# A change to a kernel

A Trainium2 kernel in raw Bass. Each change is traced through the code before it is run; then its result is given, and at the end why.

## The inputs

From the reference program:

~~~python
kernel_name = 'mk_hybrid_d2_jaxref_r8_86ac23'
~~~

The reference program's inputs, by name, type and shape:

~~~text
L0_attn_a_x: float32 [4, 512, 128]
L0_attn_a_Wq: float32 [1024, 128]
L0_attn_a_Wk: float32 [1024, 128]
L0_attn_a_Wv: float32 [1024, 128]
L0_attn_a_Wg: float32 [8, 128]
L0_attn_a_bg: float32 [8]
L0_attn_a_Wo: float32 [128, 1024]
L0_attn_a_qk_gain: float32 []
L0_attn_b_norm1_w: float32 [128]
L0_attn_b_norm2_w: float32 [128]
L0_attn_b_g_wq: float32 [128, 128]
L0_attn_b_g_kv_down: float32 [128, 32]
L0_attn_b_g_k_up: float32 [32, 32]
L0_attn_b_g_v_up: float32 [32, 32]
L0_attn_b_g_wo: float32 [128, 128]
L0_attn_b_l_wq: float32 [128, 128]
L0_attn_b_l_wk: float32 [128, 32]
L0_attn_b_l_wv: float32 [128, 32]
L0_attn_b_l_wo: float32 [128, 128]
L0_ffn_wqkv: float32 [2, 128, 1536]
L0_ffn_q_scale: float32 [2, 64]
L0_ffn_k_scale: float32 [2, 64]
L0_ffn_wo: float32 [2, 512, 128]
L0_ffn_ln_g: float32 [2, 128]
L0_ffn_ln_b: float32 [2, 128]
L0_ffn_w1: float32 [2, 128, 682]
L0_ffn_b1: float32 [2, 682]
L0_ffn_w2: float32 [2, 341, 128]
L0_ffn_b2: float32 [2, 128]
L1_attn_a_Wq: float32 [128, 128]
L1_attn_a_Wk: float32 [128, 128]
L1_attn_a_Wv: float32 [128, 128]
L1_attn_a_Wfc: float32 [128, 128]
L1_attn_b_ln_gamma: float32 [128]
L1_attn_b_ln_beta: float32 [128]
L1_attn_b_q_gamma: float32 [64]
L1_attn_b_k_gamma: float32 [64]
L1_attn_b_w_q: float32 [128, 128]
L1_attn_b_w_k: float32 [128, 128]
L1_attn_b_w_v: float32 [128, 128]
L1_attn_b_w_o: float32 [128, 128]
L1_attn_b_b_o: float32 [128]
L1_ffn_Ws: float32 [8, 128]
L1_ffn_bs: float32 [8]
L1_ffn_W1: float32 [8, 128, 128]
L1_ffn_b1: float32 [8, 128]
L1_ffn_W2: float32 [8, 128, 128]
L1_ffn_b2: float32 [8, 128]
~~~

## The kernel

This version passes the check below. Parts that the changes do not touch are left out, as marked.

~~~python
from contextlib import ExitStack
import numpy as np
import concourse.bass as bass
from concourse import mybir
STAGES = 8
ALU = mybir.AluOpType
ACT = mybir.ActivationFunctionType
F32 = mybir.dt.float32
U32 = mybir.dt.uint32
AX = mybir.AxisListType.X
P = 128
PAIR = 8
NP = 2
NB = 4
S = 512
NT = S // P
D = 128
HA, CH = 8, 64
HEADS = NB * HA
HF, DF = 8, 64
# ... lines 21 to 27 left out
HB = NG * NR
LW = 32
E = 8
TT = NB * NT
# ... lines 32 to 62 left out
    both = lambda a: np.concatenate([a, a], 1)
# ... lines 64 to 89 left out
def program(nc, x_in, w_in, c_in, r_in, out, scratch, c_at):
# ... lines 91 to 93 left out
    with ExitStack() as ctx:
        def sb(name, shape, dt=F32):
            return ctx.enter_context(nc.sbuf_tensor(name, shape, dt))
        Wt, Ct, Rt = sb("weights", [P, w_cols]), sb("consts", [P, c_cols]), sb("rows", [P, r_cols])
        def W(name, a=0, b=None):
            at, w = w_at[name]
            return Wt[:, at + a:at + (w if b is None else b)]
        def C(name, a=0, b=None):
            at, w = c_at[name]
            return Ct[:, at + a:at + (w if b is None else b)]
# ... lines 104 to 106 left out
        ident = C("ident")
        ps = ctx.enter_context(nc.psum_tensor("ps", [P, 8, 512], F32))
# ... lines 109 to 111 left out
        X = sb("X", [P, TT, D])
        XB = sb("XB", [P, 2 * NT, D])
        Y = sb("Y", [P, TT, D])
        stats = sb("stats", [P, TT, 6])
        mv = sb("mv", [P, TT, 2])
        rstd = sb("rstd", [P, 80])
        xT = sb("xT", [P, S])
        tabs = sb("tabs", [P, 2, 4, NT * DF])
        arena = sb("arena", [P, 24576])
        taken = [0]
        def carve(n):
            at = taken[0]
            taken[0] += n
            assert taken[0] <= 24576, taken
            return arena[:, at:at + n]
# ... lines 127 to 138 left out
        small = sb("small", [P, 6, 16])
# ... lines 140 to 159 left out
        g_ss = sb("g_ss", [P, 2, 16])
        g_small = sb("g_small", [P, 4, 8])
        g_mn, g_ri, g_rs = g_small[:, 0, :], g_small[:, 1, :], g_small[:, 2:4, :]
        g_rstd = sb("g_rstd", [P, 2, NT])
# ... lines 164 to 177 left out
        b_ri = sb("b_ri", [P, NR, NT, NG])
        b_ms, b_rs = sb("b_ms", [P, NT]), sb("b_rs", [P, 84])
# ... lines 180 to 187 left out
        c_w = carve(384)
        c_sums = sb("c_sums", [P, 2, HB])
        c_nm = sb("c_nm", [P, NT])
        taken[0] = 0
        m_xT, m_qT, m_kT = (carve(2 * 512).rearrange("p (z t) -> p z t", z=2) for _ in range(3))
        m_v = carve(2 * 512).rearrange("p (z j d) -> p z j d", z=2, j=NT)
        m_sq = carve(1024)
# ... lines 195 to 202 stand in the diff
        e_xT = carve(512)
        e_xs = carve(2048).rearrange("p (c t) -> p c t", c=NB)
        e_acc = carve(2048).rearrange("p (i d) -> p i d", i=TT)
        e_h = carve(1024).rearrange("p (z t) -> p z t", z=2)
        e_small = carve(6 * 128).rearrange("p (k i e) -> p k i e", k=6, i=TT)
        e_lg, e_ex, e_pr, e_oh, e_cand, e_pos = (e_small[:, k] for k in range(6))
        e_pre = carve((TT + 1) * E).rearrange("p (i e) -> p i e", e=E)
        e_m = carve(6 * 16).rearrange("p (k i) -> p k i", k=6)
        e_rstd, e_nm = (carve(TT) for _ in range(2))
        e_eo = carve(8)
        e_rt = sb("e_rt", [P, TT], U32)
        e_idx = sb("e_idx", [P, TT], U32)
        names = """lent0 lent1 lent2 lent3 ln_out pow_in pow_out dve_step act_step stage_end
            a_zero a_xT_ps a_xT a_gate_ps a_gate_in a_decay a_gsum a_spans a_gamma a_qk a_sq a_ss a_rn a_qn a_kn a_qt a_qT
            a_kt a_kT a_s a_st a_max a_exp a_raw a_sum a_p a_pt a_pT a_cross a_y a_add a_v a_vin a_wT_ps a_wT a_vo_ps a_vo
# ... lines 218 to 225 stand in the diff
        for stage in ("b_", "c_", "m_"):
            sems.update(zip([n for n in names if n[:2] == stage], [sems[n] for n in lent]))
        s = type("Sems", (), sems)
        batch_go = ctx.enter_context(nc.semaphore("batch_go"))
        batch_done = ctx.enter_context(nc.semaphore("batch_done"))
        batch_seen = ctx.enter_context(nc.semaphore("batch_seen"))
# ... lines 232 to 237 left out
        e_names = """e_b2_rows e_var e_root e_nm e_ln e_xT_ps e_xT_in e_lg_ps e_shift e_expd e_probs e_route e_xsT_ps e_xsT_in
            e_rank_ps e_rank_in e_idx_in e_up e_relu e_down e_acc_in e_tile e_kept e_sent
            e_b2_0 e_b2_1 e_b2_2 e_b2_3 e_back0 e_back1 e_back2 e_back3""".split()
# ... lines 241 to 243 left out
        g_names = """zero ln var root4 yt hin pq pk sqq sqk rk rq ss ka qa root qt kt qin kin s ttr exp pt pin
            v vin vx0 vx1 vx2 vx3 pv os ot oin out add sh h2 hnt hnin gate gin val gelu mid b2 down y dve_step pool_step""".split()
# ... lines 246 to 263 left out
        def need(eng, sem, n):
            if n > 0:
                eng.wait_ge(sem, n)
        @block.tensor
        def _(pe):
            mm, tr = pe.matmul, pe.transpose
            def transposes(bank, src):
                for j in range(NT):
                    last = tr(ps[:, bank, j * P:(j + 1) * P], src(j), ident)
                return last
            def linear_attention():
                def fold_weights(half):
                    for k in range(4):
                        h = 4 * half + k
                        last = tr(ps[:, 3, k * P:(k + 1) * P], W("a_qkv", 2048 + h * P, 2048 + (h + 1) * P), ident)
# ... lines 279 to 281 left out
                    for k in range(4):
                        h = 4 * half + k
                        last = mm(ps[:, 4, k * P:(k + 1) * P], a_wT[:, k, :], W("a_wo", h * P, (h + 1) * P),
# ... lines 285 to 290 left out
                def gates():
                    pe.wait_ge(s.a_xT, NB)
                    for i in range(TT):
                        last = mm(ps[:, 5, i * HA:(i + 1) * HA], a_xT[:, i // NT, i % NT * P:(i % NT + 1) * P], W("a_wg"),
                                  start=True, stop=True)
                    last.then_inc(s.a_gate_ps, 1)
                def decays():
                    pe.wait_ge(s.a_decay, 1)
                    for k, name in enumerate(("half0", "ones", "cross")):
                        last = mm(ps[:, 5, P * k + P:P * k + 2 * P], C(name), a_gate, start=True, stop=True)
                    last.then_inc(s.a_gsum, 1)
                def project_qk(n):
# ... lines 303 to 305 left out
                    both = W("a_qkv", 0, 2048).rearrange("p (c n) -> p c n", c=2)[:, :, h * P:(h + 1) * P]
# ... lines 307 to 353 left out
                def mix(n):
# ... lines 355 to 360 left out
                    for i in range(NT):
                        for j in range(i, NT):
                            last = mm(ps[:, 6, j * P:(j + 1) * P], a_mt[:, n % 2, i, (j - i) * P:(j - i + 1) * P],
                                      a_v[:, n % 4, i, :], start=h == i == j == 0, stop=h == HA - 1,
                                      skip_group_check=True)
# ... lines 366 to 394 left out
            def prepare(k, i):
# ... lines 396 to 406 left out
                elif i == 2 and glob:
                    pe.wait_ge(s.b_hT, k + 1)
                    need(pe, s.b_kT_in, k)
                    mm(ps[0:32, lo + 1, :], W("b_down"), xT[:, :], start=True, stop=True).then_inc(s.b_lat_ps, 1)
# ... lines 411 to 432 left out
            def windows(F):
                n0, m0 = TILES * F, GROUPS * F
                pe.wait_ge(gs.zero, F + 1)
                def scores(n, t):
# ... lines 437 to 442 left out
                    for i in range(4):
                        for hf in range(2):
                            rows = slice(64 * hf, 64 * hf + 64)
# ... lines 446 to 506 left out
                def turn_out(n):
                    N = n0 + n
                    pe.wait_ge(gs.os, N + 1)
                    pe.wait_ge(gs.vin, n0 + tiles_by(n + 3))
                    need(pe, gs.add, N)
                    for c in range(4):
                        last = tr(ps[:, 2, c * P:(c + 1) * P], g_os[:, c * P:(c + 1) * P], ident)
                    last.then_inc(gs.ot, 1)
# ... lines 515 to 586 left out
            def small_heads():
                unit = lambda U: (U // NR, U % NR, U < 16)
                def scores(U, j, gp):
# ... lines 590 to 596 left out
                    for hh in range(2):
                        rows = slice(64 * gp + 32 * hh, 64 * gp + 32 * hh + 32)
# ... lines 599 to 601 left out
                def values(U, j):
# ... lines 603 to 608 left out
                    for g in range(NG):
                        rows = slice(32 * g, 32 * g + 32)
# ... lines 611 to 642 left out
            def head_attention():
                def project(u):
# ... lines 645 to 648 left out
                    mm(ps[:, u % 2, 0:384], c_xT[:, z % 2, j * P:(j + 1) * P], c_w, start=True, stop=True)\
                        .then_inc(s.c_qkv, 1)
                def sum_products(u):
                    pe.wait_ge(s.c_prod, u + 1)
                    need(pe, s.c_shift, u - 1)
                    for d in range(HD):
                        last = mm(ps[:, 2 + u % 2, 0:256], ident, c_prod[:, u % 2, d, :], start=d == 0, stop=d == HD - 1)
# ... lines 656 to 660 left out
                def rows_out(z):
                    pe.wait_ge(s.c_os, NT * z + NT)
                    need(pe, s.c_oT, z)
                    transposes(5, lambda j: c_os[:, z % 2, j, :]).then_inc(s.c_oT_ps, 1)
                    pe.wait_ge(s.c_oT, z + 1)
                    need(pe, s.c_add, z)
                    for j in range(NT):
                        last = mm(ps[:, 6, j * P:(j + 1) * P], c_oT[:, j * P:(j + 1) * P], W("c_fc"),
                                  start=True, stop=True)
                    last.then_inc(s.c_out, 1)
                for t in range(-3, TT + 3):
# ... lines 672 to 678 left out
                    if t >= 6 and (t - 6) % NT == 0:
                        rows_out((t - 6) // NT)
            def full_attention():
                def turn_x(z):
                    pe.wait_ge(gs.ln, 5 * NB + z + 1)
                    need(pe, s.m_vin, z)
                    transposes(7, lambda j: Y[:, NT * z + j, :]).then_inc(s.m_xT_ps, 1)
                def project_qk(z):
                    pe.wait_ge(s.m_xT, z + 1)
                    need(pe, s.m_qT, z)
                    need(pe, s.m_kT, z)
                    for c in range(2):
                        for j in range(NT):
                            last = mm(ps[:, 5 + c, j * P:(j + 1) * P], m_xT[:, z % 2, j * P:(j + 1) * P],
                                      W("d_qkv", 128 * c, 128 * c + 128), start=True, stop=True)
                    last.then_inc(s.m_qk, 1)
                def project_v(z):
                    need(pe, s.m_vin, z)
                    for j in range(NT):
                        last = mm(ps[:, 7, j * P:(j + 1) * P], m_xT[:, z % 2, j * P:(j + 1) * P],
                                  W("d_qkv", 2 * P, 3 * P), start=True, stop=True)
                    last.then_inc(s.m_v, 1)
                def turn_qk(z):
                    pe.wait_ge(s.m_norm, z + 1)
                    transposes(5, lambda j: m_qn[:, j, :]).then_inc(s.m_tq, 1)
                    transposes(6, lambda j: m_kn[:, j, :]).then_inc(s.m_tk, 1)
                def scores(n):
                    z, i = n // NT, n % NT
                    pe.wait_ge(s.m_qT, z + 1)
                    pe.wait_ge(s.m_kT, z + 1)
                    need(pe, s.m_exp, n)
                    for h in range(2):
                        rows = slice(DF * h, DF * h + DF)
                        last = mm(ps[:, h, :], m_qT[rows, z % 2, i * P:(i + 1) * P], m_kT[rows, z % 2, :],
                                  start=True, stop=True)
                    last.then_inc(s.m_s, 1)
                def turn_probs(n):
                    pe.wait_ge(s.m_exp, n + 1)
                    need(pe, s.m_pT_a, n)
                    need(pe, s.m_pT_b, n)
                    for h in range(2):
                        for j in range(NT):
                            last = tr(ps[:, 2 + h, j * P:(j + 1) * P], m_p[:, n % 2, h, j * P:(j + 1) * P], ident)
                    last.then_inc(s.m_tp, 1)
                def values(n):
                    z = n // NT
                    pe.wait_ge(s.m_pT_a, n + 1)
# ... lines 726 to 752 stand in the diff
                        turn_x((t + 5) // NT)
                    if before_batch(t, 4):
                        project_qk((t + 4) // NT)
                    if before_batch(t, 2):
                        project_v((t + 2) // NT)
                    if rows_at(t - 1):
                        values(t - 1)
            def experts(k):
# ... lines 761 to 765 left out
                def logits(c):
# ... lines 767 to 770 left out
                    for j in range(NT):
                        last = mm(ps[:, 2, E * j:E * j + E], e_xT[:, j * P:(j + 1) * P], W("e_ws"), start=True, stop=True)
# ... lines 773 to 777 left out
                def ranks(c):
# ... lines 779 to 781 left out
                    mm(ps[:, 2, 64:96], C("before"), oh, start=True, stop=True)
                    mm(ps[:, 2, 96:128], C("ones"), oh, start=True, stop=True).then_inc(es.e_rank_ps, 1)
                def up(q):
# ... lines 785 to 788 left out
                    mm(ps[:, 4 + q % 2, :], W("e_w1", 128 * e, 128 * e + 128), e_xs[:, c, :],
                       start=True, stop=True).then_inc(es.e_up, 1)
                def down(q):
# ... lines 792 to 794 left out
                    for j in range(NT):
                        last = mm(ps[:, 6 + q % 2, j * P:(j + 1) * P], e_h[:, q % 2, j * P:(j + 1) * P],
                                  W("e_w2", 128 * e, 128 * e + 128), start=True, stop=True)
# ... lines 798 to 854 left out
        def _(act):
            steps_done = Count()
            after = chain(act, s.act_step, steps_done)
            copy = lambda o, i: act.activation(o, i, ACT.Copy)
            def linear_attention():
                def keep_x(z):
                    act.wait_ge(s.a_xT_ps, z + 1)
                    copy(a_xT[:, z, :], ps[:, 7 - z % 2, :]).then_inc(s.a_xT, 1)
# ... lines 863 to 872 left out
                def exps(n):
# ... lines 874 to 876 left out
                    for j in range(NT):
                        last = act.activation(a_e[:, j, :], a_sc[:, j, :], ACT.Exp, bias=nma[:, c + j:c + j + 1],
                                              scale=-1.0, accum_out=rsa[:, c + j:c + j + 1])
# ... lines 880 to 886 left out
                def fold_weights(half):
                    act.wait_ge(s.a_wT_ps, half + 1)
                    need(act, s.a_vo_ps, half)
                    copy(a_wT, ps[:, 3, :].rearrange("p (h d) -> p h d", h=4)).then_inc(s.a_wT, 1)
# ... lines 891 to 893 left out
                def keep_q(n):
                    act.wait_ge(s.a_qt, n + 1)
                    need(act, s.a_st, n - 1)
                    copy(a_qT[:, n % 2, :], ps[:, 2, :]).then_inc(s.a_qT, 1)
                def keep_k(n):
                    act.wait_ge(s.a_kt, n + 1)
                    need(act, s.a_st, n - 1)
                    copy(a_kT[:, n % 2, :], ps[:, 2, :]).then_inc(s.a_kT, 1)
                def squares(n):
                    act.wait_ge(s.a_qk, n + 1)
                    need(act, s.a_ss, n)
                    act.activation(a_sq[:, :, 0:P], ps[:, 0:2, :].rearrange("p b (i d) -> p (b i) d", d=P), ACT.Square,
                                   scale=float(P) ** -0.5)\
                        .then_inc(s.a_sq, 1)
                def keep_probs(n):
                    act.wait_ge(s.a_pt, n + 1)
                    need(act, s.a_y, n - 1)
                    copy(a_mt[:, n % 2, :, 0:P], ps[:, 2, :].rearrange("p (j t) -> p j t", j=NT)).then_inc(s.a_pT, 1)
                def keep_values(n):
                    act.wait_ge(s.a_v, n + 1)
                    need(act, s.a_y, n - 3)
                    copy(a_v[:, n % 4], ps[:, 7, :].rearrange("p (j d) -> p j d", j=NT)).then_inc(s.a_vin, 1)
# ... lines 916 to 940 left out
            def prepare(k, i):
# ... lines 942 to 946 left out
                elif i == 3 and glob:
# ... lines 948 to 950 left out
                    copy(b_latT[0:32, :], ps[0:32, lo + 1, :]).then_inc(s.b_lat_in, 1)
                elif i == 7:
                    act.wait_ge(s.b_ss, k + 1)
                    after(act.activation(b_rs[:, :], b_rs[:, :], ACT.Ln))
                    act.activation(b_rs[:, :], b_rs[:, :], ACT.Exp, scale=-0.5).then_inc(s.b_rn, 1)
                elif i == 13:
                    act.wait_ge(s.b_tps, k + 1)
                    copy(b_qT[:, k % 2], ps[:, lo, :]).then_inc(s.b_qT_in, 1)
            def windows(F):
# ... lines 960 to 967 left out
                def keep_values(n):
# ... lines 969 to 973 left out
                    copy(g_v[:, j, :], ps[:, 2, :]).then_inc(gs.vin, 1)
                def keep_qk(n):
# ... lines 976 to 978 left out
                    copy(g_qT, ps[:, 6, :].rearrange("p (c t) -> p c t", c=4)).then_inc(gs.qin, 1)
# ... lines 980 to 982 left out
                def keep_out(n):
# ... lines 984 to 986 left out
                    copy(g_oT, ps[:, 2, :].rearrange("p (c t) -> p c t", c=4)).then_inc(gs.oin, 1)
# ... lines 988 to 1002 left out
                def keep_h(g):
# ... lines 1004 to 1006 left out
                    copy(g_hT[64:128, g % 2, 1:S], ps[64:128, 3, 0:S - 1]).then_inc(gs.hin, 1)
                def keep_hn(g):
# ... lines 1009 to 1011 left out
                    act.activation(g_hnT, ps[:, 7, :], ACT.Identity, scale=W("f_cols", 8 * l, 8 * l + 1),
                                   bias=W("f_cols", 8 * l + 1, 8 * l + 2)).then_inc(gs.hnin, 1)
# ... lines 1014 to 1052 left out
            def small_heads():
                def finish(U, j):
                    k = (U - 5) // NR
                    if U % NR == 1 and 0 <= k < 2 * NB and j == 2:
                        act.wait_ge(s.b_oT_ps, k + 1)
                        copy(b_oT, ps[:, 7, :]).then_inc(s.b_oT_in, 1)
                for U in range(34):
                    k, glob = U // NR, U < 16
                    for j in range(NT):
                        if U < 32:
                            for gp in range(2):
# ... lines 1064 to 1068 left out
                                act.activation(b_p[:, U % 2, 2 * gp:2 * gp + 2, at:at + n], ps[:, b:b + 2, 0:n],
                                               ACT.Exp, scale=float(HD) ** -0.5).then_inc(s.b_exp, 1)
# ... lines 1071 to 1073 left out
            def head_attention():
                def norm_out(z):
                    act.wait_ge(s.c_nm, z + 1)
                    for j in range(NT):
                        last = act.activation(Y[:, NT * z + j, :], X[:, NT * z + j, :], ACT.Identity,
                                              scale=g_rstd[:, 0, j:j + 1], bias=c_nm[:, j:j + 1])
                    last.then_inc(gs.ln, 1)
                def keep_kv(u):
                    act.wait_ge(s.c_qkv, u + 1)
                    need(act, s.c_mix, u - 3)
                    copy(c_kv[:, u % 4, :], ps[:, u % 2, 128:384]).then_inc(s.c_kv, 1)
                def exps(u):
                    act.wait_ge(s.c_shift, u + 1)
                    act.activation(c_e[:, u % 2], c_e[:, u % 2], ACT.Exp, scale=float(HD) ** -0.5).then_inc(s.c_exp, 1)
                copy(c_w[:, 0:256].rearrange("p (b d h) -> p b d h", b=2, h=HB),
                     W("c_qkv", 0, 256).rearrange("p (b h d) -> p b d h", b=2, h=HB))
                copy(c_w[:, 256:384], W("c_qkv", 256, 384)).then_inc(s.c_w, 1)
                for t in range(-4, TT + 3):
                    z = (t + 4) // NT
                    if (t + 4) % NT == 0 and z < NB:
                        norm_out(z)
                    z = (t + 3) // NT
                    if (t + 3) % NT == 0 and 0 <= z < NB:
                        act.wait_ge(s.c_xT_ps, z + 1)
                        need(act, s.c_qkv, NT * (z - 1))
                        copy(c_xT[:, z % 2, :], ps[:, 4, :]).then_inc(s.c_xT, 1)
                    if 0 <= t + 1 < TT:
                        keep_kv(t + 1)
                    if t >= 6 and (t - 6) % NT == 0:
# ... lines 1103 to 1105 left out
                        copy(c_oT, ps[:, 5, :]).then_inc(s.c_oT, 1)
                    if 0 <= t - 1 < TT:
                        exps(t - 1)
            def full_attention():
                scale = float(DF) ** -0.5
                def keep_x(z):
                    act.wait_ge(s.m_xT_ps, z + 1)
                    need(act, s.m_v, z - 1)
                    act.activation(m_xT[:, z % 2, :], ps[:, 7, :], ACT.Identity, scale=W("d_cols", 0, 1),
                                   bias=W("d_cols", 1, 2)).then_inc(s.m_xT, 1)
                def squares(z):
                    act.wait_ge(s.m_qk, z + 1)
                    need(act, s.m_ss, z)
                    act.activation(m_sq.rearrange("p (b n) -> p b n", b=2), ps[:, 5:7, :], ACT.Square)\
                        .then_inc(s.m_sq, 1)
                def keep_values(z):
                    act.wait_ge(s.m_v, z + 1)
                    need(act, s.m_pv, NT * (z - 1))
                    copy(m_v[:, z % 2], ps[:, 7, :].rearrange("p (j d) -> p j d", j=NT)).then_inc(s.m_vin, 1)
                def keep_q(z):
                    act.wait_ge(s.m_tq, z + 1)
                    need(act, s.m_s, NT * (z - 1))
                    act.activation(m_qT[:, z % 2, :], ps[:, 5, :], ACT.Copy, scale=W("d_cols", 2, 3)).then_inc(s.m_qT, 1)
                def exps(n):
# ... lines 1130 to 1148 stand in the diff
                    if rows_at(t - 1):
                        keep_probs(t - 1)
                    if rows_at(t):
                        exps(t)
                    if before_batch(t, 1):
                        keep_q((t + 1) // NT)
                    if before_batch(t, 5):
# ... lines 1156 to 1160 left out
            def experts(k):
                b, n = NB * k, E * NB
                def norm(c):
                    act.wait_ge(es.e_nm, b + c + 1)
                    for i in range(NT * c, NT * c + NT):
                        last = act.activation(e_xl[:, i, :], X[:, i, :], ACT.Identity,
                                              scale=e_rstd[:, i:i + 1], bias=e_nm[:, i:i + 1])
                    last.then_inc(es.e_ln, 1)
                def keep_xT(c):
                    act.wait_ge(es.e_xT_ps, b + c + 1)
                    need(act, es.e_lg_ps, b + c)
                    copy(e_xT[:, :], ps[:, 0, :]).then_inc(es.e_xT_in, 1)
# ... lines 1173 to 1176 left out
                def keep_routed(c):
                    act.wait_ge(es.e_xsT_ps, b + c + 1)
                    copy(e_xs[:, c, :], ps[:, 1, :]).then_inc(es.e_xsT_in, 1)
# ... lines 1180 to 1187 left out
                for q in range(n):
# ... lines 1189 to 1192 left out
                    act.activation(e_h[:, q % 2, :], ps[:, 4 + q % 2, :], ACT.Relu, bias=W("e_b1", q % E, q % E + 1))\
# ... lines 1194 to 1242 left out
        def _(dve):
# ... lines 1244 to 1248 left out
            tt, ts, stt = dve.tensor_tensor, dve.tensor_scalar, dve.scalar_tensor_tensor
# ... lines 1250 to 1266 left out
            def wide(ap, shape, axis):
                return ap.unsqueeze(axis).broadcast_to(shape)
# ... lines 1269 to 1290 left out
            def linear_attention():
# ... lines 1292 to 1330 left out
                def normalise(n):
# ... lines 1332 to 1338 left out
                    tt(a_kn, view(1), wide(root[:, 1], [P, NT, P], 2), ALU.mult).then_inc(s.a_kn, 1)
# ... lines 1340 to 1362 left out
                def add_rows(z):
                    dve.wait_ge(s.a_y, HA * (z + 1))
                    tt(stream(z), stream(z), ps[:, 6, :].rearrange("p (j d) -> p j d", j=NT), ALU.add)\
                        .then_inc(s.a_add, 1)
# ... lines 1367 to 1403 left out
            def prepare(k, i):
# ... lines 1405 to 1424 left out
                elif i == 6:
# ... lines 1426 to 1428 left out
                    stt(ss, ss, 1.0 / HD, wide(b_ms[:, :], [P, NT, 20], 2), ALU.mult, ALU.add).then_inc(s.b_ss, 1)
# ... lines 1430 to 1455 left out
            def windows(F):
                n0, m0 = TILES * F, GROUPS * F
                heads = lambda t: t.rearrange("p (h d) -> p h d", h=HF)
                def norm_out(n):
                    N = n0 + n
                    dve.wait_ge(gs.pv, N + 1)
                    need(dve, gs.ot, N)
                    tt(heads(g_os), heads(ps[:, 3, :]), wide(g_ri, [P, HF, DF], 2), ALU.mult).then_inc(gs.os, 1)
# ... lines 1464 to 1474 left out
                def rope(src, low, tabs_at, l, j, done):
                    table = lambda i: wide(tabs[:, l, i, j * DF:(j + 1) * DF], [P, HF, DF], 1)
                    tt(heads(low[0]), heads(src), table(tabs_at), ALU.mult)
                    tt(heads(low[1]), heads(src), table(tabs_at + 1), ALU.mult).then_inc(done, 1)
# ... lines 1479 to 1567 left out
            def small_heads():
# ... lines 1569 to 1575 left out
                def finish(U, j):
# ... lines 1577 to 1581 left out
                    if j == 1 and 0 <= V < 32:
# ... lines 1583 to 1589 left out
                        tt(b_os[:, :, :, r, :], o[:, :, :, 0:HD], wide(b_ri[:, r], [P, NT, NG, HD], 3), ALU.mult)\
                            .then_inc(s.b_div, 1)
                    k = (U - 5) // NR
                    if U % NR == 1 and 0 <= k < 2 * NB and j == 3:
                        dve.wait_ge(s.b_out, k + 1)
                        to = stream(k) if k < NB else X[:, NT * (k - NB):NT * (k - NB) + NT, :]
# ... lines 1596 to 1608 left out
            def head_attention():
                heads = lambda ap: ap.rearrange("p (d h) -> p d h", h=HB)
                full = [P, HD, HB, HB]
                def products(u):
                    dve.wait_ge(s.c_kv, u + 1)
                    need(dve, s.c_s, u - 1)
                    tt(c_prod[:, u % 2].rearrange("p d (h t) -> p d h t", h=HB),
                       heads(ps[:, u % 2, 0:128]).unsqueeze(3).broadcast_to(full),
                       heads(c_kv[:, u % 4, 0:128]).unsqueeze(2).broadcast_to(full), ALU.mult).then_inc(s.c_prod, 1)
                def shift(u):
# ... lines 1619 to 1624 left out
                    tt(c_e[:, u % 2], sc, wide(mxa[:, :], [P, HB, HB], 2), ALU.subtract).then_inc(s.c_shift, 1)
# ... lines 1626 to 1631 left out
                def values(u):
# ... lines 1633 to 1639 left out
                    tt(c_os[:, z % 2, j, :].rearrange("p (h d) -> p h d", h=HB), red.rearrange("p (h d) -> p h d", h=HB),
                       wide(c_sums[:, u % 2, :], [P, HB, HD], 2), ALU.mult).then_inc(s.c_os, 1)
                for t in range(-6, TT + 4):
# ... lines 1643 to 1651 left out
                    if z < NB and r == 0:
                        dve.wait_ge(gs.ln, 4 * NB + z)
                        norm_stats(0, X[:, NT * z:NT * z + NT, :])
                        norm_var(0)
                    if z < NB and r == 1:
                        dve.wait_ge(gs.root4, rooted.n)
                        stt(c_nm[:, :], mv[:, 0:NT, 0], -1.0, g_rstd[:, 0, :], ALU.mult, ALU.mult).then_inc(s.c_nm, 1)
                    if t >= 7 and (t - 7) % NT == 0:
                        z = (t - 7) // NT
                        x = X[:, NT * z:NT * z + NT, :]
                        dve.wait_ge(s.c_out, z + 1)
                        tt(x, x, ps[:, 6, :].rearrange("p (j d) -> p j d", j=NT), ALU.add).then_inc(s.c_add, 1)
                dve.wait_ge(s.c_add, NB)
            def full_attention():
                scale = float(DF) ** -0.5
                stream = lambda z: X[:, NT * z:NT * z + NT, :]
                def sums(z):
                    dve.wait_ge(s.m_sq, z + 1)
                    need(dve, s.m_norm, z)
# ... lines 1671 to 1679 stand in the diff
                    ins.then_inc(s.m_norm, 1)
                def keep_k(z):
                    dve.wait_ge(s.m_tk, z + 1)
                    need(dve, s.m_s, NT * (z - 1))
                    ts(m_kT[:, z % 2, :], ps[:, 6, :], W("d_cols", 3, 4), None, ALU.mult).then_inc(s.m_kT, 1)
                def maxima(n):
                    c = 2 * (n % 2)
                    dve.wait_ge(s.m_s, n + 1)
                    need(dve, s.m_exp, n - 1)
                    after(dve.tensor_reduce(mxa[:, c:c + 2], ps[:, 0:2, :], AX, ALU.max))
                    ts(nma[:, c:c + 2], mxa[:, c:c + 2], -scale, None, ALU.mult).then_inc(s.m_max, 1)
                def keep_probs(n):
                    dve.wait_ge(s.m_tp, n + 1)
                    need(dve, s.m_pv, n - 1)
# ... lines 1694 to 1714 stand in the diff
                    if rows_at(t - 2):
                        add_rows(t - 2)
                    if rows_at(t - 1):
                        reciprocals(t - 1)
                        keep_probs(t - 1)
                    if before_batch(t, 9):
                        z = (t + 9) // NT
                        dve.wait_ge(back_sem[z], 16)
                        norm_stats(0, stream(z))
                        norm_var(0, True)
                    if before_batch(t, 8):
                        z = (t + 8) // NT
                        norm_apply(0, Y[:, NT * z:NT * z + NT, :], stream(z), gs.ln)
                    if before_batch(t, 3):
                        sums((t + 3) // NT)
                    if before_batch(t, 2):
# ... lines 1731 to 1738 stand in the diff
                def step(ins):
                    after(ins)
                def four(ap):
                    return ap.unsqueeze(2).broadcast_to([P, NT, E])
                def variance(c):
                    for i in range(NT * c, NT * c + NT):
                        last = dve.bn_stats(stats[:, i, :], X[:, i, :])
# ... lines 1746 to 1751 left out
                def centre(c):
                    at = slice(NT * c, NT * c + NT)
                    dve.wait_ge(es.e_root, b + c + 1)
                    stt(e_nm[:, at], mv[:, at, 0], -1.0, e_rstd[:, at], ALU.mult, ALU.mult).then_inc(es.e_nm, 1)
                def shift(c):
                    at = slice(NT * c, NT * c + NT)
                    dve.wait_ge(es.e_lg_ps, b + c + 1)
                    step(tt(e_lg[:, at, :], ps[:, 2, 0:32].rearrange("p (i e) -> p i e", i=NT),
                            wide(R("bs"), [P, NT, E], 1), ALU.add))
                    step(dve.tensor_reduce(e_m[:, 0, at], e_lg[:, at, :], AX, ALU.max))
                    tt(e_lg[:, at, :], e_lg[:, at, :], four(e_m[:, 0, at]), ALU.subtract).then_inc(es.e_shift, 1)
                def route(c):
                    at = slice(NT * c, NT * c + NT)
# ... lines 1765 to 1771 left out
                    step(tt(cand, cand, wide(C("iota8"), [P, NT, E], 1), ALU.mult))
                    step(dve.tensor_reduce(e_m[:, 4, at], cand, AX, ALU.min))
                    tt(oh, wide(C("iota8"), [P, NT, E], 1), four(e_m[:, 4, at]), ALU.is_equal)
# ... lines 1775 to 1784 left out
                def places_of_all():
# ... lines 1786 to 1788 left out
                    step(tt(e_pos, e_pos, wide(e_eo, [P, TT, E], 1), ALU.add))
# ... lines 1790 to 1792 left out
                def unit(q):
# ... lines 1794 to 1799 left out
                    for j in range(NT):
                        i = NT * c + j
                        ins = stt(e_acc[:, i, :], ps[:, 6 + q % 2, j * P:(j + 1) * P], e_oh[:, i, e:e + 1],
# ... lines 1803 to 1878 left out
        def _(pool):
# ... lines 1880 to 1882 left out
                pool.tensor_tensor(rstd[:, at:at + n], rstd[:, at:at + n], C("neghalf", 0, n), ALU.pow)\
# ... lines 1884 to 1887 left out
            def linear_attention():
                def root(z):
                    r = rstd[:, NT * z:NT * z + NT]
                    pool.wait_ge(gs.var, rooted.next())
                    pool.tensor_tensor(r, r, C("neghalf", 0, NT), ALU.pow).then_inc(gs.root4, 1)
# ... lines 1893 to 1904 left out
                def roots(n):
                    r = a_rn[:, n % 2, :]
                    pool.wait_ge(s.a_ss, n + 1)
                    pool.tensor_tensor(r, r, C("neghalf", 0, 8), ALU.pow).then_inc(s.a_rn, 1)
# ... lines 1909 to 1923 left out
                    pool.tensor_tensor(g_rstd[:, 0, :], g_rstd[:, 0, :], C("neghalf", 0, NT), ALU.pow)\
# ... lines 1925 to 1956 left out
            def windows(F):
                n0, m0 = TILES * F, GROUPS * F
                halves = lambda t: t.rearrange("p (h a d) -> p h a d", h=HF, a=2)
                heads = lambda t: t.rearrange("p (h d) -> p h d", h=HF)
                def root4(k):
                    pool.wait_ge(gs.var, rooted.next())
                    pool.tensor_tensor(g_rstd[:, k, :], g_rstd[:, k, :], C("neghalf", 0, NT), ALU.pow)\
# ... lines 1964 to 1973 left out
                def roots(n):
# ... lines 1975 to 1977 left out
                    stepped_after(pool.tensor_tensor(ss[:, 8:16], ss[:, 8:16], C("neghalf", 0, 8), ALU.pow))
                    pool.tensor_tensor(heads(g_kr), heads(g_kr),
                                       ss[:, 8:16].unsqueeze(2).broadcast_to([P, HF, DF]), ALU.mult).then_inc(gs.ka, 1)
                    pool.tensor_tensor(ss[:, 0:8], ss[:, 0:8], C("neghalf", 0, 8), ALU.pow).then_inc(gs.root, 1)
                def add_bias(g):
# ... lines 1983 to 1985 left out
                    x, y = X[:, NT * z:NT * z + NT, :], Y[:, NT * z:NT * z + NT, :]
# ... lines 1987 to 2014 left out
            def head_attention():
# ... lines 2016 to 2023 left out
                for t in range(-6, TT + 1):
# ... lines 2025 to 2027 left out
                    if z < NB and r == 0:
                        pool.wait_ge(gs.var, rooted.next())
                        pool.tensor_tensor(g_rstd[:, 0, :], g_rstd[:, 0, :], C("neghalf", 0, NT), ALU.pow)\
                            .then_inc(gs.root4, 1)
            def full_attention():
                for t in range(-9, TT):
                    if before_batch(t, 9):
                        pool.wait_ge(gs.var, rooted.next())
                        pool.tensor_tensor(g_rstd[:, 0, :], g_rstd[:, 0, :], C("neghalf", 0, NT), ALU.pow)\
                            .then_inc(gs.root4, 1)
                    if before_batch(t, 7):
                        z = (t + 7) // NT
                        x = X[:, NT * z:NT * z + NT, :]
                        pool.wait_ge(gs.ln, 5 * NB + z + 1)
                        pool.tensor_tensor(x, x, R("bo").unsqueeze(1).broadcast_to([P, NT, D]), ALU.add)\
# ... lines 2043 to 2049 stand in the diff
                    r = e_rstd[:, NT * c:NT * c + NT]
                    pool.wait_ge(es.e_var, NB * k + c + 1)
                    pool.tensor_tensor(r, r, C("neghalf", 0, NT), ALU.pow).then_inc(es.e_root, 1)
                pool.wait_ge(es.e_b2_rows, 16)
                for i in range(TT):
                    if i % NT == 0:
                        pool.wait_ge(es.e_route, NB * k + i // NT + 1)
# ... lines 2057 to 2061 left out
                for i in range(TT):
# ... lines 2063 to 2066 left out
                    pool.indirect_dma_start(rows[:, :], bass.IndirectOffsetOnAxis(ap=e_idx[:, i:i + 1], axis=0),
# ... lines 2068 to 2106 left out
        def _(sp):
            sp.dma_start(X[:, :, :], x_in.rearrange("b (t p) d -> p (b t) d", p=P)).then_inc(s_x, 16)
# ... lines 2109 to 2119 left out
            def keep(to):
                sp.dma_start(to, X[:, :, :]).then_inc(es.e_kept, 16)
            def back():
                sp.wait_ge(es.e_sent, 16 * TT)
                rows = scratch.rearrange("(i p) d -> p i d", p=P)
                for z in range(NB):
                    at = slice(NT * z, NT * z + NT)
                    sp.dma_start(X[:, at, :], rows[:, at, :]).then_inc(back_sem[z], 16)
# ... lines 2128 to 2208 left out
def rows_at(n):
    return 0 <= n < TT
def kernel(**inputs):
# ... lines 2212 to 2253 left out
    rows = {"bg": a["bg"], "gain": a["qk_gain"].reshape(1), "qs": f["q_scale"].reshape(-1),
# ... lines 2255 to 2267 left out
    scratch = nc.dram_tensor("sorted_rows", (NB * S, D), f32, kind="Internal").ap()
# ... lines 2269 to 2271 left out
~~~

## The check

Each version is built for the chip and then run in the instruction-level simulator with its race detector on. The run must end, and the outputs must be finite and agree with the reference within bounds. A version can fail by a data race, a semaphore race, a deadlock, NaN or inf, wrong values, a read of memory that it has not written, or a refusal by the build. The simulator fills memory that was never written with NaN and refuses most reads of bytes that still belong to an earlier tile.

## Change 1, to the kernel above

~~~diff
--- before.py
+++ after.py
@@ -195,8 +195,8 @@
         m_qn, m_kn = (carve(512).rearrange("p (j d) -> p j d", j=NT) for _ in range(2))
         m_p = carve(2 * 1024).rearrange("p (z h s) -> p z h s", z=2, h=2)
         m_pT = carve(2 * 1024).rearrange("p (z h j t) -> p z h j t", z=2, h=2, j=NT)
-        m_os, m_oT = carve(P), carve(P)
-        m_rs = sb("m_rs", [P, 2, 2])
+        m_oT = carve(P)
+        m_rs = sb("m_rs", [P, 3, 2])
         m_rn = sb("m_rn", [P, 16])
         taken[0] = 0
         e_xl = carve(2048).rearrange("p (i d) -> p i d", i=TT)
@@ -218,8 +218,8 @@
             b_zero b_xT_ps b_hT b_lat_ps b_lat_in b_kvq b_ss b_rn b_qn b_rt b_rope b_kr b_tps b_qT_in b_kT_in
             b_s b_exp b_mask_p b_mask_v b_pv b_o_in b_rT b_div b_oT_ps b_oT_in b_out b_add b_xy
             c_w c_nm c_xT_ps c_xT c_qkv c_kv c_prod c_s c_shift c_exp c_sum c_mix c_os c_oT_ps c_oT c_out c_add
-            m_ri m_os m_oT_ps m_oT m_xT_ps m_xT m_qk m_sq m_ss m_rn m_norm m_tq m_qT m_tk m_kT m_v m_vin m_xb
-            m_s m_max m_exp m_tp m_pT_a m_pT_b m_pv m_rows m_out""".split()
+            m_ri m_oT m_row0 m_row1 m_xT_ps m_xT m_qk m_sq m_ss m_rn m_norm m_tq m_qT m_tk m_kT m_v m_vin m_xb
+            m_s m_max m_exp m_tp m_pT_a m_pT_b m_pv m_half m_out""".split()
         own = [n for n in names if n[:2] not in ("b_", "c_", "m_")]
         sems = {n: ctx.enter_context(nc.semaphore(n)) for n in own}
         lent = [n for n in own if n[:2] == "a_" or n[:4] == "lent"]
@@ -726,27 +726,28 @@
                     pe.wait_ge(s.m_pT_b, n + 1)
                     pe.wait_ge(s.m_vin, z + 1)
                     need(pe, s.m_out, n)
-                    for h in range(2):
-                        for j in range(NT):
-                            last = mm(ps[:, 4, h * DF:(h + 1) * DF], m_pT[:, n % 2, h, j, :],
-                                      m_v[:, z % 2, j, h * DF:(h + 1) * DF], start=j == 0, stop=j == NT - 1)
+                    for j in range(NT):
+                        for h in range(2):
+                            last = mm(ps[h * DF:(h + 1) * DF, 4, 0:P], m_v[:, z % 2, j, h * DF:(h + 1) * DF],
+                                      m_pT[:, n % 2, h, j, :], start=j == 0, stop=j == NT - 1, skip_group_check=True)
                     last.then_inc(s.m_pv, 1)
-                def turn_out(n):
-                    pe.wait_ge(s.m_os, n + 1)
+                def rows_out(n, h):
+                    rows = slice(DF * h, DF * h + DF)
+                    pe.wait_ge(s.m_oT, n + 1)
                     need(pe, s.m_out, n)
-                    tr(ps[:, 4, P:2 * P], m_os, ident).then_inc(s.m_oT_ps, 1)
-                def rows_out(n):
-                    pe.wait_ge(s.m_oT, n + 1)
-                    mm(ps[:, 4, 2 * P:3 * P], m_oT, W("d_wo"), start=True, stop=True).then_inc(s.m_rows, 1)
+                    if h:
+                        pe.wait_ge(s.m_row0, n + 1)
+                    mm(ps[:, 4, P * (h + 1):P * (h + 2)], m_oT[rows, :], W("d_wo")[rows, :], start=True, stop=True)\
+                        .then_inc(s.m_row1 if h else s.m_row0, 1)
                 for t in range(-5, TT + 2):
                     if rows_at(t):
                         scores(t)
                     if rows_at(t - 2):
-                        turn_out(t - 2)
+                        rows_out(t - 2, 0)
                     if rows_at(t - 1):
                         turn_probs(t - 1)
                     if rows_at(t - 2):
-                        rows_out(t - 2)
+                        rows_out(t - 2, 1)
                     if before_batch(t, 1):
                         turn_qk((t + 1) // NT)
                     if before_batch(t, 5):
@@ -1130,19 +1131,19 @@
                     c = 2 * (n % 2)
                     act.wait_ge(s.m_max, n + 1)
                     need(act, s.m_tp, n - 1)
-                    need(act, s.m_os, n - 1)
+                    need(act, s.m_out, n - 2)
                     for h in range(2):
                         last = act.activation(m_p[:, n % 2, h, :], ps[:, h, :], ACT.Exp, bias=nma[:, c + h:c + h + 1],
-                                              scale=scale, accum_out=m_rs[:, n % 2, h:h + 1])
+                                              scale=scale, accum_out=m_rs[:, n % 3, h:h + 1])
                     last.then_inc(s.m_exp, 1)
                 def keep_probs(n):
                     act.wait_ge(s.m_tp, n + 1)
                     need(act, s.m_pv, n - 1)
                     copy(m_pT[:, n % 2, 0], ps[:, 2, :].rearrange("p (j t) -> p j t", j=NT)).then_inc(s.m_pT_a, 1)
                 def keep_out(n):
-                    act.wait_ge(s.m_oT_ps, n + 1)
-                    need(act, s.m_rows, n)
-                    copy(m_oT, ps[:, 4, P:2 * P]).then_inc(s.m_oT, 1)
+                    act.wait_ge(s.m_pv, n + 1)
+                    need(act, s.m_row1, n)
+                    copy(m_oT, ps[:, 4, 0:P]).then_inc(s.m_oT, 1)
                 for t in range(-5, TT + 2):
                     if rows_at(t - 2):
                         keep_out(t - 2)
@@ -1671,9 +1672,9 @@
                     after(dve.tensor_reduce(m_rn[:, :], m_sq.rearrange("p (n d) -> p n d", d=DF), AX, ALU.add))
                     ts(m_rn[:, :], m_rn[:, :], 1.0 / DF, 1e-16, ALU.mult, ALU.max).then_inc(s.m_ss, 1)
                 def normalise(z):
-                    dve.wait_ge(s.m_rn, z + 1)
                     need(dve, s.m_tk, z)
                     for c, dst in enumerate((m_qn, m_kn)):
+                        dve.wait_ge(s.m_rn, 2 * z + c + 1)
                         src = ps[:, 5 + c, :].rearrange("p (n d) -> p n d", d=DF)
                         ins = tt(dst.rearrange("p j (h d) -> p (j h) d", d=DF), src,
                                  wide(m_rn[:, 8 * c:8 * c + 8], [P, 8, DF], 2), ALU.mult)
@@ -1694,21 +1695,17 @@
                     dve.tensor_copy(m_pT[:, n % 2, 1], ps[:, 3, :].rearrange("p (j t) -> p j t", j=NT))\
                         .then_inc(s.m_pT_b, 1)
                 def reciprocals(n):
-                    r = m_rs[:, n % 2, :]
+                    r = m_rs[:, n % 3, :]
                     dve.wait_ge(s.m_exp, n + 1)
                     dve.reciprocal(r, r).then_inc(s.m_ri, 1)
-                def norm_out(n):
-                    dve.wait_ge(s.m_pv, n + 1)
+                def add_rows(n):
+                    x, r = X[:, n, :], m_rs[:, n % 3, :]
                     dve.wait_ge(s.m_ri, n + 1)
-                    need(dve, s.m_oT_ps, n)
-                    heads = lambda a: a.rearrange("p (h d) -> p h d", h=2)
-                    tt(heads(m_os), heads(ps[:, 4, 0:P]), wide(m_rs[:, n % 2, :], [P, 2, DF], 2), ALU.mult)\
-                        .then_inc(s.m_os, 1)
-                def add_rows(n):
-                    x = X[:, n, :]
-                    dve.wait_ge(s.m_rows, n + 1)
                     dve.wait_ge(s.m_xb, n // NT + 1)
-                    tt(x, x, ps[:, 4, 2 * P:3 * P], ALU.add).then_inc(s.m_out, 1)
+                    dve.wait_ge(s.m_row1, n + 1)
+                    stt(x, ps[:, 4, P:2 * P], r[:, 0:1], x, ALU.mult, ALU.add).then_inc(s.m_half, 1)
+                    dve.wait_ge(s.m_half, n + 1)
+                    stt(x, ps[:, 4, 2 * P:3 * P], r[:, 1:2], x, ALU.mult, ALU.add).then_inc(s.m_out, 1)
                 for t in range(-9, TT + 2):
                     if rows_at(t):
                         maxima(t)
@@ -1731,8 +1728,6 @@
                         normalise((t + 2) // NT)
                     if before_batch(t, 1):
                         keep_k((t + 1) // NT)
-                    if rows_at(t - 1):
-                        norm_out(t - 1)
                 dve.wait_ge(s.m_out, TT)
             def experts(k):
                 b, n = NB * k, E * NB
@@ -2043,7 +2038,9 @@
                             .then_inc(s.m_xb, 1)
                     if before_batch(t, 3):
                         pool.wait_ge(s.m_ss, (t + 3) // NT + 1)
-                        pool.tensor_tensor(m_rn[:, :], m_rn[:, :], C("neghalf", 0, 16), ALU.pow).then_inc(s.m_rn, 1)
+                        for c in range(2):
+                            r = m_rn[:, 8 * c:8 * c + 8]
+                            pool.tensor_tensor(r, r, C("neghalf", 0, 8), ALU.pow).then_inc(s.m_rn, 1)
             def experts(k):
                 rows = out.rearrange("b t d -> (b t) d") if k else scratch
                 for c in range(NB):
~~~

### Trace

1. The hunks in order.
 - Buffers: `m_os` is dropped, `m_oT` moves 128 floats down in the arena, and `m_rs` becomes [P,3,2].
 - Names: m_os, m_oT_ps and m_rows leave; m_row0, m_row1 and m_half enter.
 - PE: `values` writes a transposed result to bank 4, columns 0:128. `turn_out` goes, and `rows_out(n, h)` writes columns 128:256 or 256:384.
 - ACT: `exps` waits m_out and uses slot n % 3. `keep_out` waits m_pv and m_row1.
 - DVE: `normalise` waits per half. `norm_out` goes, and `add_rows` becomes two `stt`.
 - Pool: the power on `m_rn` becomes two halves with two increments.

2. Names. The first changed line had m_ri m_os m_oT_ps m_oT and now has m_ri m_oT m_row0 m_row1, four for four. In the second, m_half replaces m_rows. The stage therefore takes as many lent semaphores as before, and later names keep their positions. The clearing between stages is left out. What can be checked is that every new count is waited on: m_row0 by PE, m_row1 and m_half by DVE, m_oT by PE, each up to 16. No increment is left outstanding behind `dve.wait_ge(s.m_out, TT)`.

3. Shapes of `values`. lhsT is `m_v[:, z % 2, j, h*64:(h+1)*64]`, [128 keys, 64]. rhs is `m_pT[:, n % 2, h, j, :]`, [128 keys, 128 queries]. The product is [64, 128], and the target `ps[64h:64h+64, 4, 0:128]` matches, starting at partition 0 or 64. Summing over four j gives head output transposed, one head per half of the partitions, which is what the old transpose produced, except unnormalised.

4. Do the two interleaved groups clear each other's bits? At j=0, h=0 starts in quadrants 0-1 and h=1 in quadrants 2-3. The Trainium skill's PSUM page says a first matmul clears the bank only on the quadrants it writes, and that groups in different quadrants of one bank are independent. For j=1..3 each adds to its own sum. Both use all 128 rows, so they differ by column tile only, which that page allows in one bank.

5. `rows_out`: lhsT `m_oT[rows, :]` is [64,128], and rhs `W("d_wo")[rows, :]` is [64,128] from the same partitions. Output is [128,128]. The old contraction index was h*64+d, so the rows split correctly by head. h=0 and h=1 are different row tiles writing one bank, a collision if in flight together. `if h: pe.wait_ge(s.m_row0, n + 1)` with the increment on the h=0 matmul orders them. For n=0 the wait is 1; for n=15 it is 16. Between them stands `turn_probs`, in banks 2 and 3. `scores` writes banks 0 and 1. The following `values` waits `need(pe, s.m_out, n)`, so it cannot overlap the h=1 row tile either.

6. Does the h=1 start damage h=0's result in columns 128:256? It clears bits, not data, and nothing later accumulates there. DVE reads valid data.

7. Bank 4 across engines. ACT reads 0:128 after `act.wait_ge(s.m_pv, n + 1)`, the last matmul of the group. PE writes again only after `pe.wait_ge(s.m_oT, n + 1)`, ACT's completion. DVE reads after m_row1 n+1. PE's `values(n+1)` waits m_out n+1, the second `stt`. ACT's next read follows that group. So PE, ACT, PE, DVE, PE alternate strictly.

8. `m_oT` reuse: `keep_out(n)` waits m_row1 at n. Row1 follows row0 through the wait in step 5, so both readers of n-1 are finished before the overwrite.

9. `m_rs` slots. `exps(n)` writes slot n % 3, last used by n-3. `need(act, s.m_out, n - 2)` means the second `stt` of n-3 completed; the first completed earlier by the m_half wait, and the reciprocal by m_ri. Trip n=3 waits 1, which is row 0 finished, slot 0. Trip n=15 waits 13, row 12, slot 0. Trips 0 to 2 use fresh slots. The removed m_os wait had no other job: `m_p` slot n % 2 is protected by m_tp n-1, and `nma` by m_exp in `maxima`.

10. `add_rows`: `stt(x, ps[:, 4, P:2 * P], r[:, 0:1], x, ALU.mult, ALU.add)` has one PSUM tensor, one SBUF tensor and a [P,1] fp32 pointer. That is legal. r holds reciprocal sums per query, and the output partitions are queries, so scaling after the projection is algebraically equal, head by head. The scalar is a DVE product: `dve.wait_ge(s.m_ri, n + 1)` covers the stale read the Vector page warns of. The second `stt` reads x written by the first: `dve.wait_ge(s.m_half, n + 1)` covers that. Bias ordering is retained by m_xb.

11. Deadlock, middle trip t=6. PE: `scores(6)` needs m_exp 6, from ACT trip 5. `rows_out(4,0)` needs m_oT 5, from ACT's first action in trip 6, which needs m_pv 5 from PE trip 5. `turn_probs(5)` needs m_exp 6 and the copies of row 4. `rows_out(4,1)` follows, then `values(5)` needs m_out 5 and copies of row 5. DVE trip 6: `maxima(6)` needs m_s 7, already issued by PE first. `add_rows(4)` needs m_row1 5, available before `values(5)`. `keep_probs(5)` follows. ACT `keep_probs(5)` needs m_tp 6 and m_pv 4. `exps(6)` needs m_out 4, DVE trip 5. No cycle appears.
 First trips: `values(0)` at t=1 needs no m_out, and `rows_out(0,0)` at t=2 needs m_oT 1. Last: t=17 runs `rows_out(15, ·)`, `keep_out(15)`, `add_rows(15)`; all three loops reach t=17.

12. `m_rn` halves. Pool increments twice per batch: 1,2 for z=0 and 7,8 for z=3. DVE waits 2z+c+1, the same numbers. Could the second half's increment arrive first? An instruction completes when all eight cores are done, and each core takes them in order, so counts rise in order. The halves touch columns 0:8 and 8:16, so DVE reading the first does not overlap Pool writing the second. `sums(z+1)` waits m_norm z+1, on the last product, before rewriting `m_rn`. Both tensor operands of each Pool power are 8 wide.

13. Forecast. No unordered access, unmet count, illegal operand or changed value was found. Growth is 8 bytes per partition in `m_rs`, against less arena use. The riskiest new access is the pair of row-tile writes into bank 4; `pe.wait_ge(s.m_row0, n + 1)` closes it. The version should pass; the unseen stage clearing remains the residual doubt.

Verdict before the run: it passes the check (chance of passing: 88 in 100).

### Result

The version passed the check. It also gave the right result on a Trainium2 chip.

## Why change 1 passed

A near version failed with a data race:

~~~text
PsumBankConflict: PSUM bank conflict (core 0): DVE READ(ps) and the earlier PE WRITE(ps) both use PSUM bank 4, partitions 0-31, and nothing orders them: the earlier instruction is PE instruction #7283 and engine DVE is only synchronized with PE instructions through #7274.
Prior Instruction I-11242 :  PE Matmult wait:S[lent2]>=1 out=[dt.float32@ps_set+2304:[[4096, 128], [1, 128]]] in=[dt.float32@weights_set+923406:[[14242, 64], [1, 128]], dt.float32@arena_set+1583104:[[24576, 64], [1, 128]]] start_tensor_calc=True stop_tensor_calc=True tile_size=(64, 128) tile_position=(64, 0)  update:S[lent3]++1
[cut]
~~~

From that version to this one:

~~~diff
--- before.py
+++ after.py
@@ -1703,7 +1703,6 @@
                     dve.wait_ge(s.m_ri, n + 1)
                     dve.wait_ge(s.m_xb, n // NT + 1)
-                    dve.wait_ge(s.m_row0, n + 1)
+                    dve.wait_ge(s.m_row1, n + 1)
                     stt(x, ps[:, 4, P:2 * P], r[:, 0:1], x, ALU.mult, ALU.add).then_inc(s.m_half, 1)
-                    dve.wait_ge(s.m_row1, n + 1)
                     dve.wait_ge(s.m_half, n + 1)
                     stt(x, ps[:, 4, 2 * P:3 * P], r[:, 1:2], x, ALU.mult, ALU.add).then_inc(s.m_out, 1)
~~~

The place most likely to break is bank 4 in `add_rows`. `rows_out(n, 0)` fills columns 128:256 and `rows_out(n, 1)` fills columns 256:384 of that one bank, on all 128 partitions. The PSUM page's rule decides: two engines may not use one bank × quadrant at once, whatever the columns.

The version that passes puts `dve.wait_ge(s.m_row1, n + 1)` before the first `stt`. PE has then finished both products. The next bank 4 writer, `values(n + 1)`, waits for `m_out`, so DVE has the bank to itself.

The near version began the first `stt` after `m_row0`. Its message names a DVE read and PE #7283, whose output at element 2304 is bank 4, column 256, with tile position (64, 0), wait `lent2` and update `lent3`. By the order of `names`, these are `m_row0` and `m_row1`, so this is `rows_out(0, 1)`. The eight transposes of `turn_probs` fit between #7274, likely `rows_out(0, 0)`, and #7283. The columns are disjoint, yet the bank is shared and nothing ordered the two.

The near version on a chip: not run. The PSUM page says such a collision raises an error and mostly gives the reader wrong data.

The trace in hindsight. Step 7 decided it: "DVE reads after m_row1 n+1" is the order that the near version lacked. Step 5 closes the other bank 4 hazard, between the two row tiles, with the `m_row0` wait. Recounted and right: the slots and waits of step 9 (`m_out` 1 at n=3, 13 at n=15), trip 6 in step 11, and the `m_rn` values 1, 2 to 7, 8 in step 12.

Step 2 rested on left-out lines, the clearing of lent semaphores between stages. The simulator pass shows no fault from it in this program, and the chip run gave the right result.

To carry over. When a matmul is split into parts that land in different columns of one PSUM bank, check that the other engine's first read waits for the last part written to that bank and quadrant, not only for the part that it reads, or that PE writes the later part only after that read has finished.
